# A change to a kernel

A Trainium2 kernel in raw Bass. Each change is traced through the code before it is run; then its result is given, and at the end why.

## The kernel

This version passes the check below. Parts that the changes do not touch are left out, as marked.

~~~python
import math
from contextlib import ExitStack
import concourse.bass as bass
from concourse import mybir
F32 = mybir.dt.float32
F32R = mybir.dt.float32r
BF16 = mybir.dt.bfloat16
I32 = mybir.dt.int32
U32 = mybir.dt.uint32
ALU = mybir.AluOpType
ACT = mybir.ActivationFunctionType
AX_X = mybir.AxisListType.X
P = 128
# ... lines 14 to 17 left out
BLK = 4
GRP = BLK * P
T = -(-NODES // GRP)
NPAD = T * GRP
LAST = NODES - (T - 1) * GRP
LASTP = LAST // BLK
SG = 4
SGN = SG * GRP
NSG = -(-T // SG)
KL = 5
K = 1 + SG * (KL - 1)
SLOTS = NSG * K
CELLS_ALL = NSG * SG * KL
# ... lines 31 to 33 left out
EC = -(-EDGES // P)
TAIL = EDGES - (P - 1) * EC
FULL = EDGES // (P * P)
LEFT = EDGES - FULL * P * P
LEAD = 4
CW = 800
PER = GRP // P * 2
COLS = CW // PER
OFFS = 6
# ... lines 43 to 50 stand in the diff
PADV = 2000000
MW = D + 4
KEEP = 4
# ... lines 54 to 83 left out
PIECES = ((0, 6), (6, 14), (14, 24), (24, 36), (36, 50), (50, 64), (64, 82), (82, T))
# ... lines 85 to 119 left out
def group_of(table, t, b=BLK):
    v = table.rearrange("(t p b) f -> t p (b f)", p=P, b=b)
    return v[bass.ds(t, 1)].rearrange("o p f -> (o p) f")
def slab_of(table, t):
    return table[bass.ds(t, 1)].rearrange("o p f -> (o p) f")
def build_program(nc, x, src, dst, w1, b1, w2, b2, ws0, wn0, sb0, ws1, wn1, sb1, ws2, wn2, sb2,
# ... lines 126 to 133 left out
    t_x0 = dram("t_x0", (2 * NPAD, D))
# ... lines 135 to 157 left out
    inv_n = sb("inv_n", [P, T * BLK])
    selfinv_n = sb("selfinv_n", [P, T * BLK])
    iota = sb("iota", [P, GRP])
    ident = sb("ident", [P, P])
# ... lines 162 to 196 left out
    bank = [top.enter_context(nc.psum_tensor(f"bank{i}", [P, 512], F32)) for i in range(8)]
# ... lines 198 to 208 left out
        def sem(self, name):
            self.own_sems.append(nc.alloc_semaphore(f"{self.name}_{name}"))
            return self.own_sems[-1]
# ... lines 212 to 238 left out
    def sort_and_scale():
        with ExitStack() as ctx:
            ph = Phase(ctx, "so")
            tmp, sem = ph.tile, ph.sem
            BL = FULL + 1
# ... lines 244 to 280 stand in the diff
            parted, started, ready = sem("parted"), sem("started"), sem("ready")
            picked, moved, judged, judgement = sem("picked"), sem("moved"), sem("judged"), sem("judgement")
            cummed, shifted, counted, rooted, inverted = (sem("cummed"), sem("shifted"), sem("counted"),
                                                          sem("rooted"), sem("inverted"))
            flipped, copied, kept_d = sem("flipped"), sem("copied"), sem("kept_d")
            loaded, scaled, stored = ph.sems("loaded", AHEAD), sem("scaled"), ph.sems("stored", AHEAD)
# ... lines 287 to 290 left out
            def by_block(tile):
                return tile[:, :].rearrange("p (j i) -> p j i", i=PER)
            def spread(small):
                return small[:, 0:COLS].rearrange("p (j o) -> p j o", o=1).broadcast_to([P, COLS, PER])
            def by_group(tile):
                return tile[:, :].rearrange("p (t b) -> p t b", b=BLK)
            @block.gpsimd
            def _(pool):
                pool.iota(idxi[:, :], pattern=[[1, GRP]], base=0, channel_multiplier=0).then_inc(made, 1)
                pool.iota(e_i[:, :], pattern=[[P, CW]], base=-LEAD * P, channel_multiplier=1).then_inc(made, 1)
                pool.iota(bound_i[:, :].rearrange("p (j i) -> p j i", i=PER), pattern=[[GRP, COLS], [0, PER]],
# ... lines 302 to 308 stand in the diff
                pool.memset(corner[:, :], 0.0).then_inc(made, 1)
                for k in range(KL):
                    pool.memset(low[:, k:k + 1], float(LOW[k])).then_inc(made, 1)
# ... lines 312 to 331 stand in the diff
                rest = LEFT // P
                for tile, e, off in ((si, src, 0), (di, dst, 0), (ni, dst, 1)):
                    sp.dma_start(tile[:, 0:FULL, :], e[off:off + many].rearrange("(b q p) -> q b p", q=P, p=P))\
                      .then_inc(got, 16)
                    sp.dma_start(tile[0:rest, FULL, :],
                                 e[off + many:off + many + rest * P].rearrange("(q p) -> q p", p=P))\
# ... lines 338 to 351 stand in the diff
                        load_rows(t - 2 + AHEAD)
                sp.wait_ge(copied, 2)
# ... lines 354 to 359 left out
            def _(pe):
                pe.wait_ge(made, MADE)
# ... lines 362 to 374 stand in the diff
                    pe.matmul(bank[2 + n][:, :], zeros[:, 0:P], zeros[:, :], start=True, stop=False,
                              skip_group_check=True)
                pe.wait_ge(parted, 1)
                pe.matmul(bank[0][:, 0:COLS], ones[:, :], part[:, :], start=True, stop=True).then_inc(started, 1)
# ... lines 379 to 414 left out
                pe.matmul(bank[0][:, 0:5], ones[:, :], seen[:, :], start=True, stop=True).then_inc(judgement, 1)
                pe.wait_ge(inverted, len(PIECES))
                for i, tile in enumerate((dinv_n, inv_n)):
                    for k in range(BLK):
                        last = pe.transpose(bank[2 + i][0:T, k * P:(k + 1) * P], by_group(tile)[:, :, k], ident[:, :])
# ... lines 420 to 426 stand in the diff
                    act.wait_ge(counted, i + 1)
                    a, b = PIECES[i]
                    act.activation(root[:, a:b, :], root[:, a:b, :], ACT.Sqrt).then_inc(rooted, 1)
                take_root(0)
                for t in range(T):
# ... lines 432 to 434 left out
                    act.wait_ge(loaded[t % AHEAD], t // AHEAD * 16 + 16)
# ... lines 436 to 444 left out
            def _(dve):
                steps = [0]
                def then(ins):
                    steps[0] += 1
                    ins.then_inc(chain, 1)
                    dve.wait_ge(chain, steps[0])
                flat = [t[:, :, :].rearrange("p b i -> p (b i)") for t in (si, di, ni, sf, df, nf, ends)]
                si_, di_, ni_, sf_, df_, nf_, ends_ = flat
                coded_, scrap_ = (t.rearrange("p b i -> p (b i)") for t in (coded, scrap))
# ... lines 454 to 457 left out
                dve.memset(bm_r[:, :, :], 0.0).then_inc(padded, 1)
                dve.memset(d_t[:, 0:LEAD], float(PADV))
# ... lines 460 to 526 stand in the diff
                then(dve.tensor_tensor(more[:, :], start[:, 2:COLS + 2], start[:, 1:COLS + 1], ALU.subtract))
                dve.tensor_tensor(by_block(a), by_block(above), spread(here), ALU.mult)
                then(dve.tensor_scalar(more[:, :], more[:, :], -float(GRP), 0.0, ALU.add, ALU.max))
                v = base[:, 1:COLS + 1].rearrange("p (g r) -> p g r", r=SG)
                w = more[:, :].rearrange("p (g r) -> p g r", r=SG)
                dve.tensor_tensor(by_block(c), by_block(rank), spread(start), ALU.subtract)
                then(dve.tensor_copy(v[:, :, 1], w[:, :, 0]))
                dve.tensor_tensor(c[:, :], c[:, :], a[:, :], ALU.subtract)
                then(dve.tensor_tensor(v[:, :, 2], v[:, :, 1], w[:, :, 1], ALU.add))
                then(dve.tensor_tensor(v[:, :, 3], v[:, :, 2], w[:, :, 2], ALU.add))
                dve.tensor_scalar(over[:, :], c[:, :], float(GRP), None, ALU.is_ge)
# ... lines 538 to 569 stand in the diff
                def upward(n, m):
                    return iota[:, 0:m].rearrange("p (o i) -> p o i", o=1).broadcast_to([P, n, m])
                def lay_values(j):
                    if j >= 2:
# ... lines 574 to 584 stand in the diff
                    dve.wait_ge(moved, LAST_ROUND[i] + 1)
                    t0, t1 = PIECES[i]
                    at = t0 * BLK % 256 * 2
# ... lines 588 to 593 stand in the diff
                def count_nodes(i):
                    dve.wait_ge(shifted, i + 1)
                    t0, t1 = PIECES[i]
                    dve.tensor_tensor(deg[:, t0:t1, 1:BLK], cum[:, t0 + 1:t1 + 1, 1:BLK],
# ... lines 598 to 612 stand in the diff
                    dve.tensor_tensor(parts[n % PARTS][:, :, 0:m],
                                      spot[:, LEAD + n * PACK:LEAD + n * PACK + m].rearrange("p (o c) -> p o c", o=1)
                                      .broadcast_to([P, P, m]), ramp[:, :, 0:m], ALU.is_equal).then_inc(picked, 1)
                    for i in range(len(PIECES) - 1):
# ... lines 617 to 619 left out
                            count_nodes(i)
                        if n == LAST_ROUND[i] + (3 if i < 3 else 4):
# ... lines 622 to 633 stand in the diff
                then(last)
                for what, lo, hi in ((sums[0], 0, 3 * P), (sums[1], 3 * P, CELLS_ALL)):
                    v = what[:, 0:(hi - lo) * 4].rearrange("p (s f) -> p s f", f=4)
                    dve.scalar_tensor_tensor(out=near[:, lo:hi], in0=v[:, :, 3], scalar=256.0,
                                             in1=v[:, :, 2], op0=ALU.mult, op1=ALU.add)
# ... lines 639 to 656 stand in the diff
                    a1 = 1 + r * (KL - 1)
                    dve.tensor_copy(placed(idx)[:, :, a1:a1 + KL - 1], by_four(node)[:, :, r, 0:KL - 1])
                    last = dve.tensor_copy(placed(dcol)[:, :, a1:a1 + KL - 1], by_four(near)[:, :, r, 0:KL - 1])
                then(last)
                then(dve.scalar_tensor_tensor(out=filled[:, :], in0=near[:, :], scalar=0.0, in1=filled[:, :],
                                              op0=ALU.is_ge, op1=ALU.mult))
                dve.tensor_reduce(seen[:, 3:4], filled[:, :], AX_X, ALU.add)
                then(dve.tensor_tensor(by_four(near)[:, :, :, KL - 1], by_four(near)[:, :, :, KL - 1],
                                       apart[:, :].rearrange("p (o r) -> p o r", o=1).broadcast_to([P, NSG, SG]),
                                       ALU.add))
                then(dve.tensor_tensor(by_four(near)[:, :, :, KL - 1], by_four(near)[:, :, :, KL - 1],
# ... lines 668 to 674 stand in the diff
                then(dve.tensor_copy(total[:, :], bank[0][:, 0:5]))
                dve.tensor_tensor(total[:, 0:1], total[:, 0:1], total[:, 1:2], ALU.add)
                dve.tensor_scalar(total[:, 4:5], total[:, 4:5], float(NODES), None, ALU.not_equal)
                dve.tensor_scalar(total[:, 3:4], total[:, 3:4], float(EDGES - NODES), None, ALU.not_equal)
                then(dve.tensor_scalar(total[:, 2:3], total[:, 2:3], float(NODES), None, ALU.not_equal))
# ... lines 680 to 702 left out
    class EdgeRows:
        def __init__(self, ph, table, width, split=False):
# ... lines 705 to 713 left out
            self.gathered = ph.sems("rows_gathered", 2 * SG)
# ... lines 715 to 892 left out
    def load(sp, q, to, what, loaded, free=None, slots=2):
        if free is not None and not (isinstance(q.t, int) and q.t < slots):
            wait_for(sp, free, q.t - (slots - 1))
        sp.dma_start(to, what).then_inc(loaded, 16)
    def store(sp, q, to, what, made, stored):
        wait_for(sp, made, q.t + 1)
        sp.dma_start(to, what).then_inc(stored[q.d % len(stored)], 16)
    def all_stored(sp, *stored):
        for sems in stored:
            for u, sem in enumerate(sems):
# ... lines 903 to 913 left out
    def general_slots():
        with ExitStack() as ctx:
            ph = Phase(ctx, "gs")
            row, spot = ph.tile("row", [P, SLOTS], I32), ph.tile("spot", [P, 1], I32)
            spot_f = ph.tile("spot_f", [P, 1])
            made, link = ph.sem("made"), ph.sem("link")
            block = ctx.enter_context(nc.Block())
            def by_slot(tile):
                return tile[:, :].rearrange("p (g k) -> p g k", k=K)
            @block.gpsimd
            def _(pool):
                pool.iota(by_slot(row)[:, :, 0:1], pattern=[[0, NSG], [0, 1]], base=0, channel_multiplier=1)\
                    .then_inc(made, 1)
                pool.iota(by_slot(row)[:, :, 1:K], pattern=[[SGN, NSG], [P, K - 1]], base=0,
                          channel_multiplier=1).then_inc(made, 1)
                pool.iota(spot[:, :], pattern=[[0, 1]], base=0, channel_multiplier=1).then_inc(made, 1)
            @block.vector
            def _(dve):
                dve.wait_ge(made, 3)
# ... lines 933 to 941 left out
                dve.memset(spot[:, :], 0).then_inc(link, 1)
                dve.wait_ge(link, 2)
    summed_for = []
    def general_sums(table, width, kind="rows"):
        JUNK = NPAD + P
        sums = sums_by_width[width]
        with ExitStack() as ctx:
            ph = Phase(ctx, f"sums{len(summed_for)}")
            summed_for.append(table)
            si, di = ph.tile("src", [P, EC], I32), ph.tile("dst", [P, EC], I32)
# ... lines 952 to 957 left out
            same, scrap = ph.tile("same", [P, P]), ph.tile("scrap", [P, P])
# ... lines 959 to 961 left out
            part = ph.tile("part", [P, width])
            degs = ph.tile("degs", [P, T, BLK])
            made, filled, got, link = ph.sem("made"), ph.sem("filled"), ph.sem("got"), ph.sem("link")
            spread, matched, gathered = ph.sem("spread"), ph.sem("matched"), ph.sem("gathered")
            aimed, weighed, summed = ph.sem("aimed"), ph.sem("weighed"), ph.sem("summed")
            parted, added, copied = ph.sem("parted"), ph.sem("added"), ph.sem("copied")
# ... lines 968 to 971 left out
            def _(sp):
                sp.wait_ge(filled, 1)
# ... lines 974 to 982 left out
                sp.dma_start(sums[NPAD:NPAD + P, 0:width], zero[:, 0:width]).then_inc(copied, 16)
                sp.dma_start(sums[JUNK:JUNK + P, 0:width], zero[:, 0:width]).then_inc(copied, 16)
                moves = T + 2
                if kind != "ones":
                    sp.dma_start(table[NPAD:2 * NPAD, :], table[0:NPAD, :]).then_inc(copied, 16)
# ... lines 988 to 998 left out
                else:
                    sp.wait_ge(copied, 16 * moves)
                    sp.dma_start(table[0:NPAD, :], sums[0:NPAD, 0:width]).then_inc(copied, 16)
                    sp.wait_ge(copied, 16 * (moves + 1))
            @block.gpsimd
            def _(pool):
                pool.iota(jrow[:, :], pattern=[[0, 1]], base=JUNK, channel_multiplier=1).then_inc(made, 1)
                pool.iota(nowhere[:, :], pattern=[[0, EC]], base=NPAD, channel_multiplier=1).then_inc(made, 1)
                pool.memset(before[:, :], 0.0).then_inc(made, 1)
                pool.memset(ones[:, :], 1.0).then_inc(made, 1)
                pool.memset(rows[:, :], 1.0 if kind == "ones" else 0.0).then_inc(made, 1)
                pool.memset(theirs[:, :], 0.0).then_inc(made, 1)
                pool.wait_ge(made, 6)
                pool.affine_select(out=before[:, :], in_=before[:, :], compare_op=ALU.is_ge, fill=1.0,
                                   base=0, pattern=[[1, P]], channel_multiplier=-1).then_inc(made, 1)
                pool.wait_ge(copied, 16 * (T + (3 if kind != "ones" else 2)))
                with pool.Fori(0, EC) as c:
                    wait_for(pool, aimed, c + 1)
                    if gathers:
                        pool.indirect_dma_start(
                            out=rows[:, :], out_offset=None, in_=table[0:NPAD, :],
                            in_offset=bass.IndirectOffsetOnAxis(ap=s_now[:, :], axis=0),
                            bounds_check=NPAD - 1, oob_is_err=False).then_inc(gathered, 16)
                    if gathers == 2:
                        pool.indirect_dma_start(
                            out=theirs[:, :], out_offset=None, in_=table[0:NPAD, :],
                            in_offset=bass.IndirectOffsetOnAxis(ap=d_now[:, :], axis=0),
                            bounds_check=NPAD - 1, oob_is_err=False).then_inc(gathered, 16)
                    wait_for(pool, parted, c + 1)
                    pool.indirect_dma_start(
                        out=sums, out_offset=bass.IndirectOffsetOnAxis(ap=to_now[:, :], axis=0),
                        in_=part[:, :], in_offset=None, compute_op=ALU.add).then_inc(added, 16)
            @block.tensor
            def _(pe):
                pe.wait_ge(made, 7)
# ... lines 1034 to 1047 left out
            def _(dve):
                dve.memset(zero[:, :], 0.0).then_inc(link, 1)
                dve.memset(si[:, :], NOWHERE)
                dve.wait_ge(made, 7)
                dve.tensor_copy(di[:, :], nowhere[:, :]).then_inc(link, 1)
                dve.tensor_copy(junk[:, :], jrow[:, :]).then_inc(link, 1)
                dve.wait_ge(link, 3)
                dve.memset(ahead[:, :], 0.0).then_inc(filled, 1)
                dve.wait_ge(got, 64)
                links = 7 + (3 if gathers == 2 else 0)
                with dve.Fori(0, EC) as c:
                    at = [0]
                    def then(ins):
                        at[0] += 1
                        ins.then_inc(link, 1)
                        dve.wait_ge(link, c * links + (3 + at[0]))
# ... lines 1064 to 1086 left out
                    dve.memset(scrap[:, 0:1], 0.0).then_inc(weighed, 1)
                    dve.wait_ge(summed, c + 1)
                    dve.tensor_copy(part[:, :], bank[1][:, 0:width]).then_inc(parted, 1)
    def scale_degrees():
        with ExitStack() as ctx:
            ph = Phase(ctx, "scl")
            deg = ph.tile("deg", [T, GRP])
# ... lines 1094 to 1096 left out
            got, rooted, made = ph.sem("got"), ph.sem("rooted"), ph.sem("made")
            turned, kept, link = ph.sem("turned"), ph.sem("kept"), ph.sem("link")
            block = ctx.enter_context(nc.Block())
            @block.sync
            def _(sp):
                sp.dma_start(deg[:, :], deg_d).then_inc(got, 16)
                sp.wait_ge(made, 2)
                sp.dma_start(dinv_d, root[:, :]).then_inc(kept, 16)
                sp.dma_start(inv_d, b[:, :]).then_inc(kept, 16)
                sp.wait_ge(kept, 32)
# ... lines 1107 to 1111 left out
            def _(pe):
                pe.wait_ge(made, 2)
# ... lines 1114 to 1117 left out
                last.then_inc(turned, 1)
            @block.vector
            def _(dve):
                steps = [0]
                def then(ins):
                    steps[0] += 1
                    ins.then_inc(link, 1)
                    dve.wait_ge(link, steps[0])
                dve.wait_ge(got, 16)
                dve.tensor_scalar(a[:, :], deg[:, :], 1.0, None, ALU.add).then_inc(rooted, 1)
# ... lines 1128 to 1133 left out
                dve.memset(bn_mv[:, :], 0.0).then_inc(made, 2)
# ... lines 1135 to 1142 left out
    def scale_x():
        with ExitStack() as ctx:
            ph = Phase(ctx, "sx")
            xin, xout = ph.pair("in", [P, GRP], n=4), ph.pair("out", [P, GRP], n=4)
# ... lines 1147 to 1173 left out
    def gcn_first():
        with ExitStack() as ctx:
            ph = Phase(ctx, "g1")
            e = EdgeRows(ph, t_x0, D, split=True)
            own_rows, xin = ph.pair("own", [P, GRP]), ph.pair("x", [P, GRP])
# ... lines 1179 to 1277 left out
    def gcn_second():
        with ExitStack() as ctx:
# ... lines 1280 to 1284 left out
            held, turned = ph.sem("held"), ph.sem("turned")
# ... lines 1286 to 1450 left out
    def sage_second():
        with ExitStack() as ctx:
# ... lines 1453 to 1455 left out
            xin = ph.pair("x", [P, GRP])
# ... lines 1457 to 1462 left out
            kept, added, rested = ph.sem("kept"), ph.sem("added"), ph.sem("rested")
# ... lines 1464 to 1575 left out
    def sage_third():
        with ExitStack() as ctx:
# ... lines 1578 to 1582 left out
            loaded, added, turned = ph.sems("loaded"), ph.sem("added"), ph.sem("turned")
# ... lines 1584 to 1698 left out
    def attend(kept):
        XS = 8
# ... lines 1701 to 1875 left out
    def batch_normed(kept):
        XS = 8
        with ExitStack() as ctx:
            ph = Phase(ctx, "bn")
            ln = PairedLayerNorm(ph)
            hin, xin = ph.pair("h", [P, GRP], n=XS), ph.pair("x", [P, GRP], n=XS)
            y, xout = ph.pair("y", [P, GRP], n=4), ph.pair("xout", [P, GRP], n=4)
            loaded_h, loaded_x = ph.sems("loaded_h", XS), ph.sems("loaded_x", XS)
            scaled, turned, stored = ph.sem("scaled"), ph.sem("turned"), ph.sems("stored", 4)
# ... lines 1885 to 2033 left out
    with top:
# ... lines 2035 to 2049 left out
        with nc.sbuf_tensor("kept", [P, -(-T // KEEP) * GRP], F32) as kept:
# ... lines 2051 to 2077 left out
~~~

## The check

Each version is built for the chip and then run in the instruction-level simulator with its race detector on. The run must end, and the outputs must be finite and agree with the reference within bounds. A version can fail by a data race, a semaphore race, a deadlock, NaN or inf, wrong values, a read of memory that it has not written, or a refusal by the build. The simulator fills memory that was never written with NaN and refuses most reads of bytes that still belong to an earlier tile. The race detector takes semaphore waits and drains, with what follows from them, as order. Queue order serves between TensorE's matmuls and transposes, except in the row-tile case below; on another engine it does not order a compute instruction's write after an earlier compute instruction's read, whatever the distance. It also counts as data races, when nothing orders them, two engines on one PSUM bank and 32-partition quadrant, reads included; two matmuls from different row tiles of one tiling mode into one bank and quadrant; and two Pool instructions in which different Q7 cores both read or both write the same 16 partitions, the cores being counted from each operand's start partition. A wait on an engine's compute instruction covers its earlier compute instructions. Most reads of SBUF or PSUM bytes last written under another tensor's name are refused, padding included.

## Change 1, to the kernel above

~~~diff
--- before.py
+++ after.py
@@ -43,8 +43,13 @@
 CELLS = 2 * BLK
 PACK = 16
 PIECE = 8 * PACK
-AHEAD = 11
+AHEAD = 29
+FRESH = 10
+SPENT = 12
 FAR = 1e6
+MID = 195
+JUDGE_ROUND = 2
+JUDGED_AT = 3
 PARTS = 3
 SELF = 1 << 22
 NOWHERE = 1 << 20
@@ -244,37 +249,47 @@
             si, di, ni = (tmp(n, [P, BL, P], I32) for n in ("src_i", "dst_i", "next_i"))
             sf, df, nf = (tmp(n, [P, BL, P]) for n in ("src_f", "dst_f", "next_f"))
             ends = tmp("ends", [P, BL, P])
-            coded, scrap = (t[:, :, :].bitcast(F32) for t in (si, di))
+            coded, scrap = (t[:, :, :].bitcast(F32) for t in (ni, di))
             seen, total = tmp("seen", [P, 5]), tmp("total", [P, 5])
             ones, zeros = tmp("ones", [P, P]), tmp("zeros", [P, 512], BF16)
             below, corner = tmp("below", [P, P]), tmp("corner", [P, P])
             idxi = tmp("iota_i", [P, GRP], I32)
             shift_i = tmp("shift_i", [P, PER], I32)
             e_f, bound, shift = tmp("edge_f", [P, CW]), tmp("bound", [P, CW]), tmp("shift", [P, PER])
+            since = tmp("since", [P, CW])
+            far_iota = tmp("far_iota", [P, CELLS])
             low, width, apart = tmp("low", [P, KL]), tmp("width", [P, KL]), tmp("apart", [P, SG])
             s_t, d_t = tmp("src_t", [P, CW]), tmp("dst_t", [P, CW])
             loop, d, rank = tmp("loop", [P, CW]), tmp("d", [P, CW]), tmp("rank", [P, CW])
             i1, i2, i3 = (tmp(f"int{i}", [P, CW], I32) for i in range(3))
-            e_i, bound_i, cell_i = i1, i2, i3
+            e_i, bound_i, since_i = i1, i2, i3
             a, b, c = (tmp(f"a{i}", [P, CW]) for i in range(3))
+            high_i, rest_i = c[:, :].bitcast(I32), tmp("rest_i", [P, CW], I32)
             above, over = tmp("above", [P, CW]), tmp("over", [P, CW])
             part, start = tmp("part", [P, COLS]), tmp("start", [P, COLS + 2])
             here, more, step = (tmp(n, [P, COLS]) for n in ("here", "more", "step"))
             base = tmp("base", [P, COLS + 1])
-            quad, cell = tmp("quad", [P, CW]), tmp("cell", [P, CW])
+            cell = tmp("cell", [P, CW])
             slot = e_f
             spot, ramp = tmp("spot", [P, CW], BF16), tmp("ramp", [P, P, PACK], BF16)
-            pack = [s_t, tmp("pack", [P, CW])]
+            pack, pack_e = [s_t, tmp("pack", [P, CW])], rest_i[:, :].bitcast(F32)
             hot, lit = tmp("hot", [P, PIECE, OFFS]), tmp("lit", [P, PIECE, CELLS])
             value = [tmp(f"value{u}", [P, PIECE, OFFS, 2]) for u in range(2)]
             count = [tmp(f"count{u}", [P, PIECE, CELLS]) for u in range(2)]
             parts = [tmp(f"parts{u}", [P, P, PACK], BF16) for u in range(PARTS)]
             filled, node, near = (tmp(n, [P, CELLS_ALL]) for n in ("filled", "node", "near"))
             spare = tmp("spare", [P, NSG])
+            lows_i = node[:, :].bitcast(I32)
             cum = tmp("cum", [P, T + 1, BLK])
             deg, root = tmp("deg", [P, T, BLK]), tmp("root", [P, T, BLK])
             rows = [t[:, :, :, :].rearrange("p c o f -> p (c o f)")[0:T, 0:GRP] for t in value]
-            xin = [tmp(f"x{u}", [P, GRP]) for u in range(AHEAD)]
+            spent = [t[:, 0:GRP] for t in (d, rank, a, b, c, above, over, loop, bound, since)] +\
+                    [t[:, 0:GRP].bitcast(F32) for t in (i1, i2)]
+            told = [t[:, :, :].rearrange("p b i -> p (b i)")[:, 0:GRP] for t in (sf, df, nf, ends)] +\
+                   [t[:, :, :].rearrange("p b i -> p (b i)")[:, 0:GRP].bitcast(F32) for t in (si, di, ni)]
+            xin = [tmp(f"x{u}", [P, GRP])[:, :] for u in range(FRESH)] + spent + told
+            assert len(spent) == SPENT and len(xin) == AHEAD
+            freed = sem("freed")
             made, padded, got, weighted = sem("made"), sem("padded"), sem("got"), sem("weights")
             chain, cast, marked = sem("chain"), sem("cast"), sem("marked")
             turned, kept, zeroed = sem("turned"), sem("kept"), sem("zeroed")
@@ -302,7 +317,14 @@
                           base=0, channel_multiplier=0).then_inc(made, 1)
                 pool.iota(shift_i[:, :], pattern=[[KL, PER]], base=24 - KL * LEAD, channel_multiplier=0)\
                     .then_inc(made, 1)
-                pool.iota(cell_i[:, :], pattern=[[1, CW]], base=20 - LEAD, channel_multiplier=0).then_inc(made, 1)
+                pool.iota(since_i[:, :].rearrange("p (j i) -> p j i", i=PER), pattern=[[GRP, COLS], [P, PER]],
+                          base=1 - GRP, channel_multiplier=1).then_inc(made, 1)
+                pool.iota(high_i.rearrange("p (k i) -> p k i", i=4), pattern=[[2, CW // 4], [0, 4]],
+                          base=-2 - MID, channel_multiplier=0).then_inc(made, 1)
+                pool.iota(rest_i[:, :].rearrange("p (k i) -> p k i", i=4), pattern=[[0, CW // 4], [P, 4]],
+                          base=-256, channel_multiplier=1).then_inc(made, 1)
+                pool.iota(lows_i.rearrange("p (g k) -> p g k", k=KL), pattern=[[GRP, CELLS_ALL // KL], [0, KL]],
+                          base=256, channel_multiplier=0).then_inc(made, 1)
                 pool.memset(zeros[:, :], 0.0).then_inc(made, 1)
                 pool.memset(ident[:, :], 0.0).then_inc(made, 1)
                 pool.memset(below[:, :], 0.0).then_inc(made, 1)
@@ -312,20 +334,20 @@
                     pool.memset(width[:, k:k + 1], float(WIDE[k])).then_inc(made, 1)
                 for r in range(SG):
                     pool.memset(apart[:, r:r + 1], float(SPARE * r + 1)).then_inc(made, 1)
-                pool.wait_ge(made, 9 + 2 * KL + SG)
+                pool.wait_ge(made, 12 + 2 * KL + SG)
                 for tile, base in ((ident, 0), (below, 1), (corner, 1 - P)):
                     pool.affine_select(out=tile[:, :], in_=tile[:, :], compare_op=ALU.not_equal, fill=1.0,
                                        base=base, pattern=[[-1, P]], channel_multiplier=1).then_inc(made, 1)
-            MADE = 12 + 2 * KL + SG
+            MADE = 15 + 2 * KL + SG
             @block.sync
             def _(sp):
                 def load_rows(t):
                     if t == T - 1:
-                        sp.dma_start(xin[t % AHEAD][0:LASTP, :],
+                        sp.dma_start(xin[t % AHEAD][0:LASTP],
                                      x[(T - 1) * GRP:NODES, :].rearrange("(p b) f -> p (b f)", b=BLK))\
                           .then_inc(loaded[t % AHEAD], 16)
                     else:
-                        sp.dma_start(xin[t % AHEAD][:, :], group_of(x[0:(T - 1) * GRP, :], t))\
+                        sp.dma_start(xin[t % AHEAD], group_of(x[0:(T - 1) * GRP, :], t))\
                           .then_inc(loaded[t % AHEAD], 16)
                 sp.wait_ge(padded, 2)
                 many = FULL * P * P
@@ -338,14 +360,21 @@
                       .then_inc(got, 16)
                     sp.dma_start(tile[rest:rest + 1, FULL, 0:LEFT - rest * P - off],
                                  e[off + many + rest * P:EDGES].rearrange("(o p) -> o p", o=1)).then_inc(got, 16)
-                for t in range(AHEAD):
+                for t in range(FRESH):
                     load_rows(t)
                 sp.wait_ge(padded, 4)
                 for to, what in loads:
                     sp.dma_start(to, what, allow_slow_non_contiguous=True).then_inc(weighted, 16)
+                sp.wait_ge(freed, 1)
+                for t in range(FRESH, FRESH + SPENT):
+                    load_rows(t)
                 for t in range(T):
+                    if t == JUDGED_AT:
+                        sp.wait_ge(freed, 2)
+                        for n in range(FRESH + SPENT, AHEAD):
+                            load_rows(n)
                     sp.wait_ge(scaled, t + 1)
-                    sp.dma_start(group_of(t_x0[0:NPAD, :], t), xin[t % AHEAD][:, :])\
+                    sp.dma_start(group_of(t_x0[0:NPAD, :], t), xin[t % AHEAD])\
                       .then_inc(stored[t % AHEAD], 16)
                     if 0 <= t - 2 < T - AHEAD:
                         sp.wait_ge(stored[(t - 2) % AHEAD], (t - 2) // AHEAD * 16 + 16)
@@ -362,13 +391,13 @@
                 for n in range(4):
                     pe.matmul(bank[4 + n][:, :], zeros[:, 0:P], zeros[:, :], start=True, stop=False,
                               skip_group_check=True)
+                pe.wait_ge(marked, 1)
+                for n in range(BL):
+                    last = pe.transpose(bank[2 + n // 4][:, n % 4 * P:(n % 4 + 1) * P], coded[:, n, :], ident[:, :])
+                last.then_inc(turned, 1)
                 pe.wait_ge(cast, 1)
                 for n in range(BL):
                     last = pe.transpose(bank[n // 4][:, n % 4 * P:(n % 4 + 1) * P], sf[:, n, :], ident[:, :])
-                last.then_inc(turned, 1)
-                pe.wait_ge(marked, 1)
-                for n in range(BL):
-                    last = pe.transpose(bank[2 + n // 4][:, n % 4 * P:(n % 4 + 1) * P], coded[:, n, :], ident[:, :])
                 last.then_inc(turned, 1)
                 pe.wait_ge(kept, 4)
                 for n in range(2):
@@ -420,7 +449,7 @@
                 last.then_inc(flipped, 1)
             @block.scalar
             def _(act):
-                act.wait_ge(turned, 1)
+                act.wait_ge(turned, 2)
                 act.activation(s_t[:, LEAD:LEAD + 512], bank[0][:, :], ACT.Copy).then_inc(kept, 1)
                 act.activation(s_t[:, LEAD + 512:CW], bank[1][:, 0:CW - LEAD - 512], ACT.Copy).then_inc(kept, 1)
                 def take_root(i):
@@ -460,67 +489,44 @@
                 dve.memset(s_t[:, 0:LEAD], 0.0)
                 dve.memset(start[:, :], 0.0)
                 dve.memset(base[:, :], 0.0)
-                dve.memset(cum[:, 0:1, :], 256.0)
+                dve.memset(cum[:, 0:1, :], -257.0 - 256.0 * MID)
                 dve.memset(ln_eps[:, :], LN_EPS)
                 then(dve.memset(ones[:, :], 1.0))
                 dve.wait_ge(made, MADE)
                 dve.tensor_copy(iota[:, :], idxi[:, :])
                 dve.tensor_copy(e_f[:, :], e_i[:, :])
                 dve.tensor_copy(bound[:, :], bound_i[:, :])
-                dve.tensor_scalar(cell_i[:, :], cell_i[:, :], 3, 2, ALU.logical_shift_right, ALU.logical_shift_left)
                 then(dve.tensor_scalar(shift_i[:, :], shift_i[:, :], 3, None, ALU.logical_shift_right))
-                dve.tensor_copy(cell[:, :], cell_i[:, :])
+                dve.tensor_copy(since[:, :], since_i[:, :])
                 then(dve.tensor_copy(shift[:, :], shift_i[:, :]))
-                dve.tensor_scalar(cell[:, :], cell[:, :], -1.0, 12.0 - FAR, ALU.mult, ALU.add)
+                dve.tensor_scalar(far_iota[:, :], iota[:, 0:CELLS], FAR, None, ALU.add)
                 then(dve.tensor_scalar(shift[:, :], shift[:, :], -1.0, 1.0, ALU.mult, ALU.add))
                 dve.tensor_copy(ramp[:, :, :], iota[:, 0:P].rearrange("p (i o) -> p i o", o=1)
                                 .broadcast_to([P, P, PACK]))
                 dve.wait_ge(got, 16 * 9)
                 dve.tensor_copy(df_, di_)
                 then(dve.tensor_copy(nf_, ni_))
+                then(dve.tensor_tensor(ends_, df_, nf_, ALU.not_equal))
+                dve.scalar_tensor_tensor(out=coded_, in0=ends_, scalar=float(SELF), in1=df_,
+                                         op0=ALU.mult, op1=ALU.add).then_inc(marked, 1)
                 dve.tensor_copy(sf_, si_).then_inc(cast, 1)
-                then(dve.tensor_tensor(ends_, df_, nf_, ALU.not_equal))
-                dve.scalar_tensor_tensor(out=coded_, in0=ends_, scalar=-float(SELF), in1=df_,
-                                         op0=ALU.mult, op1=ALU.add).then_inc(marked, 1)
-                dve.wait_ge(turned, 2)
+                dve.tensor_copy(a[:, :], high_i)
+                then(dve.tensor_copy(b[:, :], rest_i[:, :]))
+                then(dve.tensor_scalar(i2[:, :], b[:, :].bitcast(I32), 16, None, ALU.logical_shift_right))
+                then(dve.tensor_tensor(rest_i[:, :], i2[:, :], a[:, :].bitcast(I32), ALU.bitwise_or))
+                dve.wait_ge(turned, 1)
                 dve.tensor_copy(d_t[:, LEAD:LEAD + 512], bank[2][:, :]).then_inc(kept, 1)
                 then(dve.tensor_copy(d_t[:, LEAD + 512:CW], bank[3][:, 0:CW - LEAD - 512]))
-                then(dve.tensor_scalar(loop[:, :], d_t[:, :], 0.0, None, ALU.is_lt))
-                then(dve.scalar_tensor_tensor(out=d[:, :], in0=loop[:, :], scalar=float(SELF), in1=d_t[:, :],
+                dve.tensor_scalar(loop[:, :], d_t[:, :], float(SELF), None, ALU.is_ge).then_inc(kept, 1)
+                then(dve.scalar_tensor_tensor(out=a[:, :], in0=d_t[:, :], scalar=float(1 - SELF), in1=bound[:, :],
+                                              op0=ALU.add, op1=ALU.is_equal))
+                then(dve.tensor_tensor(a[:, :], a[:, :], since[:, :], ALU.mult))
+                dve.tensor_reduce(part[:, :], by_block(a), AX_X, ALU.add).then_inc(parted, 1)
+                dve.tensor_tensor(rank[:, :], e_f[:, :], d_t[:, :], ALU.subtract)
+                then(dve.scalar_tensor_tensor(out=d[:, :], in0=loop[:, :], scalar=-float(SELF), in1=d_t[:, :],
                                               op0=ALU.mult, op1=ALU.add))
-                dve.tensor_tensor(rank[:, :], e_f[:, :], d[:, :], ALU.subtract)
-                then(dve.tensor_copy(i1[:, :], d[:, :]))
-                dve.tensor_scalar(i2[:, :], i1[:, :], 2, None, ALU.logical_shift_right)
-                dve.tensor_scalar(i3[:, :], i1[:, :], BLK - 1, None, ALU.bitwise_and)
-                then(dve.tensor_scalar(i1[:, :], i1[:, :], GRP - 1, None, ALU.bitwise_and))
-                dve.tensor_copy(quad[:, :], i2[:, :])
-                dve.tensor_copy(b[:, :], i3[:, :])
-                then(dve.tensor_copy(a[:, :], i1[:, :]))
-                dve.tensor_tensor(cell[:, :], cell[:, :], b[:, :], ALU.add)
-                then(dve.scalar_tensor_tensor(out=a[:, :], in0=a[:, :], scalar=float(GRP - 1), in1=loop[:, :],
-                                              op0=ALU.is_equal, op1=ALU.mult))
-                then(dve.tensor_tensor(a[:, :], a[:, :], rank[:, :], ALU.mult))
-                dve.tensor_reduce(part[:, :], by_block(a), AX_X, ALU.add).then_inc(parted, 1)
-                dve.tensor_tensor(above[:, :], d[:, :], bound[:, :], ALU.is_ge).then_inc(kept, 1)
-                dve.wait_ge(kept, 4)
-                then(dve.scalar_tensor_tensor(out=c[:, :], in0=above[:, :], scalar=-float(GRP), in1=d[:, :],
-                                              op0=ALU.mult, op1=ALU.add))
-                then(dve.scalar_tensor_tensor(out=c[:, :], in0=c[:, :], scalar=float(GRP), in1=bound[:, :],
-                                              op0=ALU.add, op1=ALU.subtract))
-                then(dve.tensor_tensor(a[:, :], rank[:, :], c[:, :], ALU.subtract))
-                then(dve.tensor_tensor(a[:, :], a[:, :], loop[:, :], ALU.mult))
-                then(dve.tensor_tensor(c[:, :], c[:, :], a[:, :], ALU.add))
-                then(dve.tensor_scalar(c[:, :], c[:, :], 0.0, 65000.0, ALU.max, ALU.min))
-                for n, what in enumerate((s_t, c)):
-                    then(dve.tensor_copy(i1[:, :], what[:, :]))
-                    dve.tensor_scalar(i2[:, :], i1[:, :], 8, None, ALU.logical_shift_right)
-                    then(dve.tensor_scalar(i3[:, :], i1[:, :], 255, None, ALU.bitwise_and))
-                    dve.tensor_copy(a[:, :], i2[:, :])
-                    then(dve.tensor_copy(b[:, :], i3[:, :]))
-                    dve.tensor_scalar(a[:, :], a[:, :], 1.0, None, ALU.add)
-                    then(dve.tensor_scalar(i2[:, :], b[:, :].bitcast(I32), 16, None, ALU.logical_shift_right))
-                    then(dve.tensor_tensor(pack[n][:, :].bitcast(I32), i2[:, :], a[:, :].bitcast(I32),
-                                           ALU.bitwise_or))
+                dve.tensor_tensor(above[:, :], d[:, :], bound[:, :], ALU.is_ge)
+                then(dve.tensor_copy(i1[:, :], d_t[:, :]))
                 dve.wait_ge(started, 1)
                 then(dve.tensor_copy(start[:, 1:COLS + 1], bank[0][:, 0:COLS]))
                 dve.tensor_tensor(here[:, :], start[:, 1:COLS + 1], start[:, 0:COLS], ALU.subtract)
@@ -538,32 +544,40 @@
                 then(dve.tensor_tensor(step[:, :], base[:, 1:COLS + 1], base[:, 0:COLS], ALU.subtract))
                 then(dve.tensor_tensor(by_block(b), by_block(above), spread(step), ALU.mult))
                 then(dve.tensor_tensor(by_block(b), by_block(b), spread(base), ALU.add))
-                then(dve.scalar_tensor_tensor(out=b[:, :], in0=b[:, :], scalar=-float(GRP), in1=over[:, :],
-                                              op0=ALU.add, op1=ALU.mult))
+                dve.tensor_scalar(i2[:, :], i1[:, :], 2, None, ALU.logical_shift_right)
+                then(dve.tensor_tensor(b[:, :], b[:, :], over[:, :], ALU.mult))
+                dve.tensor_scalar(i3[:, :], i1[:, :], BLK - 1, None, ALU.bitwise_and)
                 then(dve.tensor_tensor(c[:, :], c[:, :], b[:, :], ALU.add))
-                then(dve.tensor_tensor(quad[:, :], quad[:, :], c[:, :], ALU.subtract))
-                then(dve.tensor_tensor(quad[:, :], quad[:, :], loop[:, :], ALU.mult))
-                then(dve.tensor_tensor(c[:, :], c[:, :], quad[:, :], ALU.add))
-                then(dve.tensor_copy(i1[:, :], c[:, :]))
-                dve.tensor_scalar(i2[:, :], i1[:, :], 7, None, ALU.logical_shift_right)
-                then(dve.tensor_scalar(i3[:, :], i1[:, :], P - 1, None, ALU.bitwise_and))
-                dve.tensor_copy(spot[:, :], i3[:, :])
-                then(dve.tensor_copy(a[:, :], i2[:, :]))
-                dve.scalar_tensor_tensor(out=cell[:, :], in0=a[:, :], scalar=float(BLK), in1=cell[:, :],
+                dve.tensor_copy(a[:, :], i2[:, :])
+                then(dve.tensor_copy(d[:, :], i3[:, :]))
+                dve.tensor_copy(i2[:, :], c[:, :])
+                then(dve.scalar_tensor_tensor(out=b[:, :], in0=a[:, :], scalar=float(SELF // BLK), in1=c[:, :],
+                                              op0=ALU.subtract, op1=ALU.max))
+                dve.tensor_scalar(i2[:, :], i2[:, :], 7, None, ALU.arith_shift_right)
+                then(dve.tensor_copy(i3[:, :], b[:, :]))
+                dve.tensor_copy(a[:, :], i2[:, :])
+                then(dve.tensor_scalar(i3[:, :], i3[:, :], P - 1, None, ALU.bitwise_and))
+                dve.scalar_tensor_tensor(out=by_block(b), in0=by_block(above), scalar=float(KL),
+                                         in1=shift[:, :].rearrange("p (o i) -> p o i", o=1)
+                                         .broadcast_to([P, COLS, PER]), op0=ALU.mult, op1=ALU.add)
+                then(dve.tensor_copy(spot[:, :], i3[:, :]))
+                dve.scalar_tensor_tensor(out=cell[:, :], in0=above[:, :], scalar=float(BLK), in1=d[:, :],
                                          op0=ALU.mult, op1=ALU.add)
-                then(dve.tensor_scalar(b[:, :], a[:, :], 0.0, FAR, ALU.min, ALU.mult))
-                then(dve.tensor_tensor(b[:, :], b[:, :], a[:, :], ALU.add))
-                dve.tensor_scalar(a[:, :], a[:, :], FAR, float(KL - 1), ALU.mult, ALU.add)
-                dve.scalar_tensor_tensor(out=cell[:, :], in0=loop[:, :], scalar=FAR, in1=cell[:, :],
-                                         op0=ALU.mult, op1=ALU.add)
-                then(dve.scalar_tensor_tensor(out=b[:, :], in0=above[:, :], scalar=float(KL), in1=b[:, :],
+                then(dve.tensor_tensor(slot[:, :], a[:, :], b[:, :], ALU.add))
+                then(dve.scalar_tensor_tensor(out=cell[:, :], in0=loop[:, :], scalar=FAR, in1=cell[:, :],
                                               op0=ALU.mult, op1=ALU.add))
-                then(dve.tensor_tensor(a[:, :], a[:, :], over[:, :], ALU.mult))
-                then(dve.tensor_tensor(b[:, :], b[:, :], a[:, :], ALU.add))
-                then(dve.tensor_tensor(by_block(b), by_block(b), shift[:, :].rearrange("p (o i) -> p o i", o=1)
-                                       .broadcast_to([P, COLS, PER]), ALU.add))
-                then(dve.scalar_tensor_tensor(out=slot[:, :], in0=loop[:, :], scalar=-FAR, in1=b[:, :],
-                                              op0=ALU.mult, op1=ALU.add))
+                dve.wait_ge(kept, 4)
+                then(dve.tensor_copy(i3[:, :], s_t[:, :]))
+                for n, numbers in enumerate((i3, i1)):
+                    dve.tensor_scalar(i2[:, :], numbers[:, :], 8, None, ALU.logical_shift_right)
+                    then(dve.tensor_scalar(numbers[:, :], numbers[:, :], 255, None, ALU.bitwise_and))
+                    dve.tensor_copy(a[:, :], i2[:, :])
+                    then(dve.tensor_copy(b[:, :], numbers[:, :]))
+                    dve.tensor_scalar(a[:, :], a[:, :], 1.0, None, ALU.add)
+                    then(dve.tensor_scalar(i2[:, :], b[:, :].bitcast(I32), 16, None, ALU.logical_shift_right))
+                    then(dve.tensor_tensor(pack[n][:, :].bitcast(I32), i2[:, :], a[:, :].bitcast(I32),
+                                           ALU.bitwise_or))
+                dve.memset(filled[:, 0:1], 0.0).then_inc(freed, 1)
                 def cols(tile, c0, n, m):
                     return tile[:, LEAD + c0:LEAD + c0 + n].rearrange("p (c o) -> p c o", o=1)\
                         .broadcast_to([P, n, m])
@@ -574,11 +588,13 @@
                         dve.wait_ge(moved, (j - 1) * PIECE // PACK)
                     c0, m = j * PIECE, min(PIECE, EC - j * PIECE)
                     dve.tensor_tensor(hot[:, 0:m, :], cols(slot, c0, m, OFFS), upward(m, OFFS), ALU.is_equal)
-                    then(dve.tensor_tensor(lit[:, 0:m, :], cols(cell, c0, m, CELLS), upward(m, CELLS), ALU.is_equal))
+                    then(dve.tensor_tensor(lit[:, 0:m, :], cols(cell, c0, m, CELLS),
+                                           far_iota[:, :].rearrange("p (o i) -> p o i", o=1)
+                                           .broadcast_to([P, m, CELLS]), ALU.is_equal))
                     for h in range(2):
                         dve.tensor_tensor(value[j % 2][:, 0:m, :, h], hot[:, 0:m, :], cols(pack[h], c0, m, OFFS),
                                           ALU.mult)
-                    then(dve.tensor_tensor(count[j % 2][:, 0:m, :], lit[:, 0:m, :], cols(pack[1], c0, m, CELLS),
+                    then(dve.tensor_tensor(count[j % 2][:, 0:m, :], lit[:, 0:m, :], cols(pack_e, c0, m, CELLS),
                                            ALU.mult))
                     dve.memset(filled[:, 0:1], 0.0).then_inc(ready, 1)
                 def add_ranks(i):
@@ -588,6 +604,7 @@
                     v = bank[2 + t0 * BLK // 256][:, at:at + (t1 - t0) * BLK * 2]\
                         .rearrange("p (t b f) -> p t b f", b=BLK, f=2)
                     here = cum[:, t0 + 1:t1 + 1, :]
+                    dve.tensor_scalar(by_group(inv_n)[:, t0:t1, :], v[:, :, :, 1], 0.0, None, ALU.not_equal)
                     then(dve.tensor_copy(here, v[:, :, :, 1]))
                     dve.scalar_tensor_tensor(out=here, in0=here, scalar=256.0, in1=v[:, :, :, 0],
                                              op0=ALU.mult, op1=ALU.add).then_inc(cummed, 1)
@@ -598,15 +615,29 @@
                                       cum[:, t0 + 1:t1 + 1, 0:BLK - 1], ALU.subtract)
                     then(dve.tensor_tensor(deg[:, t0:t1, 0], cum[:, t0 + 1:t1 + 1, 0], bank[1][:, t0:t1],
                                            ALU.subtract))
-                    then(dve.tensor_scalar(deg[:, t0:t1, :], deg[:, t0:t1, :], 1.0, 1.0, ALU.add, ALU.max))
+                    then(dve.tensor_scalar(deg[:, t0:t1, :], deg[:, t0:t1, :], 1.0, None, ALU.max))
                     dve.tensor_scalar(root[:, t0:t1, :], deg[:, t0:t1, :], 1.0, None, ALU.add).then_inc(counted, 1)
                 def invert_roots(i):
                     dve.wait_ge(rooted, i + 1)
                     t0, t1 = PIECES[i]
                     dve.reciprocal(by_group(dinv_n)[:, t0:t1, :], root[:, t0:t1, :]).then_inc(inverted, 1)
+                def by_slot(tile):
+                    return tile[:, :].rearrange("p (g k) -> p g k", k=KL)
+                def table(tile):
+                    return tile[:, :].rearrange("p (o k) -> p o k", o=1).broadcast_to([P, CELLS_ALL // KL, KL])
+                def judge_order():
+                    dve.tensor_reduce(seen[:, 2:3], ends_, AX_X, ALU.add)
+                    then(dve.tensor_tensor(scrap_, sf_, df_, ALU.not_equal))
+                    then(dve.tensor_tensor(scrap_, scrap_, ends_, ALU.mult))
+                    then(dve.tensor_reduce(seen[:, 1:2], scrap_, AX_X, ALU.add))
+                    then(dve.tensor_tensor(scrap_, nf_, df_, ALU.is_lt))
+                    then(dve.tensor_reduce(seen[:, 0:1], scrap_, AX_X, ALU.add))
+                    dve.memset(filled[:, 0:1], 0.0).then_inc(freed, 1)
                 for n in range(ROUNDS):
                     if n * PACK % PIECE == 0:
                         lay_values(n * PACK // PIECE)
+                    if n == JUDGE_ROUND:
+                        judge_order()
                     if n >= PARTS:
                         dve.wait_ge(moved, n - PARTS + 1)
                     m = min(PACK, EC - n * PACK)
@@ -622,12 +653,9 @@
                             invert_roots(i)
                 add_ranks(len(PIECES) - 1)
                 count_nodes(len(PIECES) - 1)
-                dve.tensor_reduce(seen[:, 2:3], ends_, AX_X, ALU.add)
-                then(dve.tensor_tensor(scrap_, sf_, df_, ALU.not_equal))
-                then(dve.tensor_tensor(scrap_, scrap_, ends_, ALU.mult))
-                then(dve.tensor_reduce(seen[:, 1:2], scrap_, AX_X, ALU.add))
-                then(dve.tensor_tensor(scrap_, nf_, df_, ALU.is_lt))
-                then(dve.tensor_reduce(seen[:, 0:1], scrap_, AX_X, ALU.add))
+                lows = lit[:, :, :].rearrange("p c o -> p (c o)")[:, 0:CELLS_ALL]
+                then(dve.tensor_copy(lows, lows_i))
+                then(dve.tensor_tensor(by_slot(lows), by_slot(lows), table(low), ALU.add))
                 sums = [t[:, :, :, :].rearrange("p c o f -> p (c o f)")[:, 0:3 * 4 * P] for t in value]
                 for n in range(4):
                     last = dve.tensor_copy(sums[n // 3][:, n % 3 * 4 * P:(n % 3 + 1) * 4 * P], bank[4 + n][:, :])
@@ -639,18 +667,13 @@
                     last = dve.scalar_tensor_tensor(out=node[:, lo:hi], in0=v[:, :, 1], scalar=256.0,
                                                     in1=v[:, :, 0], op0=ALU.mult, op1=ALU.add)
                 then(last)
-                def by_slot(tile):
-                    return tile[:, :].rearrange("p (g k) -> p g k", k=KL)
                 def by_four(tile):
                     return tile[:, :].rearrange("p (g r k) -> p g r k", r=SG, k=KL)
                 def placed(tile):
                     return tile[:, :].rearrange("p (g k) -> p g k", k=K)
-                def table(tile):
-                    return tile[:, :].rearrange("p (o k) -> p o k", o=1).broadcast_to([P, CELLS_ALL // KL, KL])
-                dve.tensor_scalar(near[:, :], near[:, :], 256.0, None, ALU.subtract)
+                dve.tensor_tensor(near[:, :], near[:, :], lows, ALU.subtract)
                 then(dve.tensor_scalar(node[:, :], node[:, :], 256.0, 0.0, ALU.subtract, ALU.max))
-                dve.tensor_reduce(spare[:, :], by_four(node)[:, :, :, KL - 1], AX_X, ALU.add)
-                then(dve.tensor_tensor(by_slot(near), by_slot(near), table(low), ALU.subtract))
+                then(dve.tensor_reduce(spare[:, :], by_four(node)[:, :, :, KL - 1], AX_X, ALU.add))
                 dve.tensor_copy(placed(idx)[:, :, 0], spare[:, :])
                 dve.tensor_tensor(by_slot(filled), by_slot(near), table(width), ALU.is_lt)
                 for r in range(SG):
@@ -668,7 +691,6 @@
                                        by_four(filled)[:, :, :, KL - 1], ALU.mult))
                 then(dve.tensor_reduce(spare[:, :], by_four(near)[:, :, :, KL - 1], AX_X, ALU.add))
                 dve.tensor_scalar(placed(dcol)[:, :, 0], spare[:, :], 1.0, None, ALU.subtract)
-                then(dve.tensor_scalar(by_group(inv_n), cum[:, 1:T + 1, :], 0.0, None, ALU.is_gt))
                 dve.tensor_reduce(seen[:, 4:5], inv_n[:, :], AX_X, ALU.add)\
                    .then_inc(judged, 1)
                 dve.wait_ge(judgement, 1)
~~~

### Trace

1. Hunks in order.
- Constants: AHEAD 11→29, FRESH, SPENT, MID=195, judge round.
- Tiles: `coded` moves from `si` to `ni`; `since`, `far_iota`, `rest_i` are added and `quad` goes; `high_i` lies in `c`, `lows_i` in `node`; `xin` is 10 fresh tiles plus 12 `spent` plus 7 `told`; semaphore `freed`.
- Pool: `cell_i` becomes `since_i`; three more iotas; made counts +3.
- SP: loads in three batches, gated by `freed`.
- PE: `coded` is transposed before `sf`. ACT waits for turned 2.
- DVE: new arithmetic for part, rank, spot, slot, cell and packs; `judge_order` moves to round 2; `lows` goes into `lit`; the presence mask moves into `add_ranks`.

2. Counts. Made: one iota replaced, three added, so 9→12 before the affine_selects and 12→15 in all; both constants match. `told` has 4+3=7 tiles and 10+12+7=29 satisfies the assert. Space: +3200 (`since`) +32 +3200 (`rest_i`) −3200 (`quad`) −2048 (one x tile) is about +1.2 KiB per partition; the total cannot be formed. Semaphores grow by 36+1; the Trainium skill gives 256 per core, and the printed ones in this phase stay near a hundred.

3. Does a DMA reach a `spent` tile still in use? `freed` 1 sits on a memset after `then(... pack[n] ...)`, whose chain wait covers all earlier DVE work. Afterwards `lay_values` reads `slot` (e_f), `cell`, `pack`, `pack_e` (rest_i), and the rounds read `spot`; none is in `spent`. `i3` is not listed either. For `told`, `freed` 2 follows the final reduce of `judge_order`; PE's reads of `sf` and `coded` precede turned 2, hence kept 4, which DVE has waited for. Closed for both.

4. SP order. Tiles 0–9 load, then weights, then freed 1, then 10–21. At t=0,1,2 SP stores; at t=2 it waits stored[0]≥16 and loads tile 29 into xin[0]. At t=3 it waits freed 2 and loads 22–28. DVE reaches round 2 without a wait on `loaded`, `scaled` or `stored`, so no printed cycle is formed. At t=70, if T=98, 68<69 loads tile 97; t=71 does not. loaded[0] has 16 then 32, as ACT's `t // AHEAD * 16 + 16` expects. The partial last tile has T−1≥82>29, so its buffer was filled earlier by a full group under the same tensor.

5. PSUM and kept. DVE reads banks 2–3 after turned 1 while PE transposes into 0–1. Kept gets two from ACT, one from the first d_t copy, one from `loop`; the second d_t copy is chained before `loop`. PE waits kept 4 before zeroing 2–3, and `started` writes bank 0 after that, so ACT's reads are finished. DVE waits started before its own kept 4, and of DVE ACT needs only `marked` and `cast`, issued before both waits, for its two. No deadlock.

6. Group ends. `d_t + (1-SELF) == bound` picks the loop edge with d=512j−1 in block j. Its rank is e−d = 128(8j+i)+p−512−(512j−1) = 512j+128i+p−511, and `since` has base 1−GRP=−511. Equal. Padding 2000000 is below SELF=4194304, so it is neither loop nor match.

7. Does dropping −GRP spoil the overflow slot? c keeps its 512, so c>>7 is 4 plus the spare's own quotient; KL−1=4, the value the old code added. c&127 is unchanged. For a loop, rank carries −SELF, so c>>7 is near −32768 and no slot 0..5 matches; `over` is false. For padding c is near −2e6 and also negative after the shift. Spot: a loop gives max(d>>2, negative)=d>>2; a normal edge gives c. A spare of 128 or more would match a wrong slot, which the old FAR term prevented; that is outside the accepted layout, as is a c below 0.

8. The edge pack. high=2k−197, rest=128i+p−256, and 256·high+rest = e−256−256·195. At e=−1 that is −257−256·MID, the new cum seed. high runs from −197 to 201 and is odd, so never zero: no subnormal fp32 pattern, and presence may be tested as v1≠0. Both halves are integers within ±256, exact in bf16; the logical shift keeps a sign bit at bit 15. Degree becomes e−e′, the same as the old difference plus one. Missing tail nodes hold 0 after a positive code, about +49,800 at 100,000 edges, and `max` 1 gives 1 as before.

9. The dst pack now takes `i1`, which includes SELF for loops. Its high part exceeds bf16 there, but `hot` is 0, and finite times 0 is 0. For real edges d>>8+1 is small and nonzero. `near` subtracts 512·group+256+low, so filled cells hold the former value; empty cells become more negative and still fail `is_ge` 0. `lows` needs CELLS_ALL (500 at T=98) of 1024 in `lit`; its last reader was chained. `node` is copied out under its own name before DVE overwrites it.

10. Cells. cell = 4·above + (d&3) + FAR for loops, against `far_iota`; the old form was 4·(group−(j−1))+(d&3), the same for groups j−1 and j. Padding stays below FAR.

11. DVE write-after-read. `i2` from `c` follows the chained `d` copy, which covers a's read of i2. `i3` from `b` follows the same wait. `b` from above/shift follows the chained `i3 &= P-1`. The i3 copy of s_t follows the chained spot copy, and kept 4 orders ACT's s_t. In the pack loop, i2's overwrite follows the chained b copy. `coded` over ni follows the chained nf copy.

12. One pair stands out: `i2 = numbers >> 8` has no wait before `numbers &= 255` in place. Read strictly, this is a write after an earlier queued read with no semaphore. The removed lines held the same shape (`i2`, `i3` from i1, then i1 &= GRP−1 in place) in a version the detector accepted. The in-place instruction itself reads the bytes on the same in-order queue, which may be what the detector counts. This stays the main open risk.

13. The new mask read of `v` in `add_ranks` stands after the same moved wait as the copy and before `cummed`, so any PE write ordered around the copy is ordered around it too. `inv_n` is complete before the `seen[:, 4:5]` reduce: the last `add_ranks` is followed by many chained waits. The rewriting of inv_n stands in left-out lines.

14. Weighing: arithmetic, counts, slot reuse and PSUM order all close. The riskiest new access is the DMA into `spent` and `told`, closed by `sp.wait_ge(freed, 1)` and `sp.wait_ge(freed, 2)`. The in-place mask of step 12 is the only candidate fault, a data race, and the accepted earlier shape speaks against it. The forecast is a pass.

Verdict before the run: it passes the check (chance of passing: 75 in 100).

### Result

The version passed the check. It also gave the right result on a Trainium2 chip.

## Why change 1 passed

A near version failed with a data race:

~~~text
RaceCondition: Single-core race (core 0)
READ(so_src_i) without proper synchronization with prior op WRITE(so_src_i) which is DVE instruction #25, but this READ is only synchronized with DVE instructions through #24.
Prior Instruction I-2852 : DVE TensorScalarPtr wait:S[so_chain]>=6 out=[dt.float32@so_src_i_set:[[896, 128], [1, 896]]] in=[dt.float32@so_ends_set:[[896, 128], [1, 896]], 4194304, dt.float32@so_dst_f_set:[[896, 128], [1, 896]]] op0=AluOpType.mult reverse0=False op1=AluOpType.add reverse1=False apply_transpose=False is_tensor_scalar_addr=False is_scalar_tensor_tensor=True is_tensor_tensor_scan=False negate_second_output=False  update:S[so_marked]++1
[cut]
~~~

From that version to this one:

~~~diff
--- before.py
+++ after.py
@@ -250,5 +250,5 @@
             sf, df, nf = (tmp(n, [P, BL, P]) for n in ("src_f", "dst_f", "next_f"))
             ends = tmp("ends", [P, BL, P])
-            coded, scrap = (t[:, :, :].bitcast(F32) for t in (si, di))
+            coded, scrap = (t[:, :, :].bitcast(F32) for t in (ni, di))
             seen, total = tmp("seen", [P, 5]), tmp("total", [P, 5])
             ones, zeros = tmp("ones", [P, P]), tmp("zeros", [P, 512], BF16)
@@ -655,5 +655,5 @@
                 count_nodes(len(PIECES) - 1)
                 lows = lit[:, :, :].rearrange("p c o -> p (c o)")[:, 0:CELLS_ALL]
-                dve.tensor_copy(lows, lows_i)
+                then(dve.tensor_copy(lows, lows_i))
                 then(dve.tensor_tensor(by_slot(lows), by_slot(lows), table(low), ALU.add))
                 sums = [t[:, :, :, :].rearrange("p c o f -> p (c o f)")[:, 0:3 * 4 * P] for t in value]
~~~

The easiest place to break was the reuse of an integer tile for `coded`. The change issues `coded_` first and only afterwards converts the source numbers with `dve.tensor_copy(sf_, si_).then_inc(cast, 1)`. So `si` must still hold its integers at that point. The line that keeps this right is `coded, scrap = (t[:, :, :].bitcast(F32) for t in (ni, di))`. The last reader of `ni` is `then(dve.tensor_copy(nf_, ni_))`, whose chain wait stands before the write.

The near version put `coded` in `si`. The message names the write of `so_src_i`, DVE instruction #25, the multiply-add by 4194304 that increments `so_marked`. It says the read is ordered only through #24. The printed lines do not name the reader; by the code it is the copy into `sf_`, the next DVE instruction, with no chain wait between, since PE's transposes of `coded` wait for `marked` first. By the code, ordering that pair would not have been enough: the copy would then take the coded bits for source numbers (not run). The diff's other line puts a chain wait between the copy into `lows` and the in-place add that reads it; it is the same kind of read after write, but the message printed does not concern that pair.

The kernel before the change also kept `coded` in `si`. There the copy into `sf_` came first, and the chain wait of `then(dve.tensor_tensor(ends_, df_, nf_, ALU.not_equal))` covered it.

The deciding rule is the message's: a DVE read after a DVE write needs a wait. The VectorE page says the same: DRAIN does not make a same-engine read-after-write safe.

The trace in hindsight. The nearest to the deciding place is step 11, "`coded` over ni follows the chained nf copy". It closes the new tile's side, but no step asks whether `si` is still intact when `sf_` is copied after `coded_`; step 14 names the loads into `spent` and `told` as the riskiest access instead. The result settles step 12's doubt for the checker: no race was reported on the in-place mask of `numbers`. Step 13 leaves the rewriting of `inv_n` to left-out lines, and step 4's T=98 is an assumption, since `T` is not printed as a number.

To carry over. When a change reorders two instructions and one of them writes into a reused tile, check that every later reader of that tile's old contents has gone before the write, and that a wait stands between them.
